# A change to a kernel

A Trainium2 kernel in Tile for eight cores. Each change is traced through the code before it is run; then its result is given, and at the end why.

## The inputs

From the reference program:

~~~python
kernel_name = 'mk_cond_resid_d1_seqx_r2_73e926'
_drawn_inputs = setup_float32
def setup_float32(seed: int=0):
    np.random.seed(seed)
    _w = jnp.asarray
    def _rec_inputs():
        import jax
        import jax.numpy as jnp
        _rk = jax.random.key(0)
        x = 0.0001044 + 1 * jax.random.normal(jax.random.fold_in(_rk, 1), (16, 512, 512), jnp.float32)
        _lenS = 512 - jax.random.randint(jax.random.fold_in(_rk, 7), (16,), 0, max(1, 512 // 4) + 1, jnp.int32)
        _lenS2 = 512 - jax.random.randint(jax.random.fold_in(_rk, 8), (16,), 0, max(1, 512 // 4) + 1, jnp.int32)
        cond_1024 = 0.00141218 + 0.997886 * jax.random.normal(jax.random.fold_in(_rk, 11), (16, 512), jnp.float32)
        return (x, cond_1024)
    x, cond_1024 = _rec_inputs()
    def _L0_cond_setup():
        import jax, jax.numpy as jnp
        import numpy as np
        B, T, C = (64, 256, 512)
        key = jax.random.key(0)
        ks = jax.random.split(key, 17)
        s_in = 1.0 / np.sqrt(C)
        def lin(kw, kb, fan_in):
            s = 1.0 / np.sqrt(fan_in)
            W = jax.random.uniform(kw, (C, fan_in), jnp.float32, -s, s)
            b = jax.random.uniform(kb, (C,), jnp.float32, -s, s)
            return (W, b)
        Wxz, bxz = lin(ks[0], ks[1], C)
        Whz, bhz = lin(ks[2], ks[3], C)
        Wxr, bxr = lin(ks[4], ks[5], C)
        Whr, bhr = lin(ks[6], ks[7], C)
        Wxh, bxh = lin(ks[8], ks[9], C)
        Whh, bhh = lin(ks[10], ks[11], C)
        Whq, bhq = lin(ks[12], ks[13], C)
        X = jax.random.normal(ks[14], (B, T, C), jnp.float32)
        h0 = jax.random.normal(ks[15], (B, C), jnp.float32)
        return {'X': X, 'h0': h0, 'Wxz': Wxz, 'bxz': bxz, 'Whz': Whz, 'bhz': bhz, 'Wxr': Wxr, 'bxr': bxr, 'Whr': Whr, 'bhr': bhr, 'Wxh': Wxh, 'bxh': bxh, 'Whh': Whh, 'bhh': bhh, 'Whq': Whq, 'bhq': bhq}
    _L0_cond_all = _L0_cond_setup()
    _L0_cond_in = {k: v for k, v in _L0_cond_all.items() if k in ('Wxz', 'bxz', 'Whz', 'bhz', 'Wxr', 'bxr', 'Whr', 'bhr', 'Wxh', 'bxh', 'Whh', 'bhh', 'Whq', 'bhq')}
    del _L0_cond_all
    return {'x': x, 'cond_1024': cond_1024, 'L0_cond_Wxz': _L0_cond_in['Wxz'], 'L0_cond_bxz': _L0_cond_in['bxz'], 'L0_cond_Whz': _L0_cond_in['Whz'], 'L0_cond_bhz': _L0_cond_in['bhz'], 'L0_cond_Wxr': _L0_cond_in['Wxr'], 'L0_cond_bxr': _L0_cond_in['bxr'], 'L0_cond_Whr': _L0_cond_in['Whr'], 'L0_cond_bhr': _L0_cond_in['bhr'], 'L0_cond_Wxh': _L0_cond_in['Wxh'], 'L0_cond_bxh': _L0_cond_in['bxh'], 'L0_cond_Whh': _L0_cond_in['Whh'], 'L0_cond_bhh': _L0_cond_in['bhh'], 'L0_cond_Whq': _L0_cond_in['Whq'], 'L0_cond_bhq': _L0_cond_in['bhq']}
def setup_float32(seed=0):
    import zlib
    import numpy as np
    out = dict(_drawn_inputs(seed))
    spreads = {}
    factors = {'cond_1024': 3.353,
     'L0_cond_bxz': 22.801,
     'L0_cond_Whz': 4.098,
     'L0_cond_bhz': 24.378,
     'L0_cond_Wxr': 8.0,
     'L0_cond_bxr': 200.0,
     'L0_cond_Whr': 8.0,
     'L0_cond_bhr': 200.0,
     'L0_cond_bxh': 4.701,
     'L0_cond_bhh': 4.614}
    for name, (base, spread) in spreads.items():
        noise = np.random.default_rng([zlib.crc32(name.encode()), seed]).standard_normal(out[name].shape)
        drawn = base * np.exp(spread * noise) if base else spread * noise
        out[name] = jnp.asarray(drawn.astype(out[name].dtype))
    for name, factor in factors.items():
        out[name] = (out[name] * factor).astype(out[name].dtype)
    return out
def setup_inputs():
    return {k: jnp.asarray(v).astype(jnp.bfloat16) for k, v in setup_float32(0).items()}
~~~

## The kernel

This version passes the check below.

~~~python
from concourse import bass, mybir
import concourse.tile as tile
BF = mybir.dt.bfloat16
F32 = mybir.dt.float32
AF = mybir.ActivationFunctionType
ALU = mybir.AluOpType
T, C = 512, 512
S = 12
L = 40
W = 32
M = W + L
NB = 2
NC = S * NB
G = 5
NT = L // G
ROWS = G * NC
GS = [5, 5, 5, 5, 5, 5, 5, 4, 1]
G0 = [sum(GS[:i]) for i in range(len(GS))]
NG = len(GS)
P = "L0_cond_"
GATES = ("r", "z", "h")
TOL2 = 2.0 ** -14
def input_shard_spec():
    ax = ("core_a", "core_b", "hbm")
    return {"x": (ax, None, None), "cond_1024": (ax, None)}
def kernel(tc, ins, outs):
    nc = tc.nc
    x, cond, out = ins["x"], ins["cond_1024"], outs[0]
    XB = T * C
    def rows_of(t, b, t0, n):
        return bass.AP(t, b * XB + t0 * C, [[L * C, S], [C, n], [1, C]])
    with (
        tc.sbuf_pool(name="const", bufs=1) as cp,
        tc.sbuf_pool(name="work", bufs=3) as wk,
        tc.sbuf_pool(name="fb", bufs=1) as fb,
        tc.sbuf_pool(name="yp", bufs=4) as yp,
        tc.psum_pool(name="ps", bufs=1) as ps,
    ):
        warm = cp.tile([128, C], BF, name="warm")
        nc.vector.memset(warm[:], 0.0)
        ident = cp.tile([128, 128], BF, name="ident")
        nc.gpsimd.memset(ident[:], 1.0)
        nc.gpsimd.affine_select(
            out=ident[:], in_=ident[:], compare_op=ALU.is_equal, fill=0.0, base=0,
            pattern=[[-1, 128]], channel_multiplier=1,
        )
        chkw = cp.tile([128, 2, 16], BF, name="chkw")
        nc.vector.memset(chkw[:, 0, :], 1.0)
        nc.vector.memset(chkw[:, 1, :], -TOL2)
        flag = cp.tile([16, 32], BF, name="flag")
        nc.vector.memset(flag[:], 0.0)
        flags = cp.tile([16, 8, 32], BF, name="flags")
        seen = cp.tile([128, 4, NC], BF, name="seen")
        seen2 = cp.tile([128, 4, NC], BF, name="seen2")
        fail = cp.tile([1, 1], mybir.dt.int32, name="fail")
        TAGS = ["pr0", "pr1", "pz", "ph0", "ph1", "q0", "q1", "q2"]
        Q = ["q0", "q1", "q2"]
        rot = [0, 0]
        def ps_any(shape, dt, q=False):
            tags = Q if q else TAGS
            tag = tags[rot[q] % len(tags)]
            rot[q] += 1
            return ps.tile(shape, dt, tag=tag, name="pst")
        xn = [cp.tile([128, C], BF, name=f"xn{i}") for i in range(2)]
        small = {g: cp.tile([16 if g == "r" else 8, 128], BF, name="small_" + g) for g in GATES}
        wnat = {}
        wT = {n: cp.tile([128, 4, C], BF, name="wT_" + n) for n in ("Wxr", "Wxz", "Wxh", "Whr", "Whz", "Whh", "Whq")}
        xTT = cp.tile([128, 4, NB, T], BF, name="xTT")
        def load_x(eng, i):
            for b in range(NB):
                eng.dma_start(out=xn[i][60 * b:60 * b + 60, :], in_=rows_of(x, b, G * i, G))
        def load_w(n):
            if n not in ("Wxr", "Wxz"):
                nc.sync.dma_start_transpose(out=wT[n][:], in_=ins[P + n][:, :])
                return
            t = cp.tile([128, 4, C], BF, name="wn_" + n)
            src = ins[P + n].rearrange("(a p) c -> p a c", p=128)
            if n == "Wxr":
                for a in (0, 2):
                    nc.sync.dma_start(out=t[:, a:a + 2, :], in_=src[:, a:a + 2, :])
            else:
                nc.sync.dma_start(out=t[:], in_=src)
            wnat[n] = t
        def load_small(eng, g, n, row):
            src = cond.rearrange("b (a p) -> b a p", p=128) if n == "cond" else ins[P + n].rearrange("(a p) -> a p", p=128)
            eng.dma_start(out=small[g][row:row + (8 if n == "cond" else 4), :], in_=src)
        load_w("Wxr")
        load_x(nc.sync, 0)
        load_x(nc.sync, 1)
        load_small(nc.scalar, "r", "bxr", 0)
        load_small(nc.scalar, "r", "bhr", 4)
        load_small(nc.gpsimd, "r", "cond", 8)
        for g in ("z", "h"):
            load_small(nc.gpsimd, g, "bx" + g, 0)
            load_small(nc.gpsimd, g, "bh" + g, 4)
        for n in ("Wxz", "Wxh", "Whr", "Whz", "Whh"):
            load_w(n)
        for b in range(NB):
            nc.sync.dma_start_transpose(out=xTT[:, :, b, :], in_=x[b, :, :])
        load_w("Whq")
        def keep_warm(n):
            wps = ps_any([128, C], F32, q=True)
            for i in range(n):
                nc.tensor.matmul(wps[:], warm[:, 0:128], warm[:], start=True, stop=True)
        keep_warm(7)
        junk = cp.tile([128, 8], BF, name="junk")
        nc.scalar.activation(junk[:], warm[:, 0:8], AF.Sigmoid)
        comb = cp.tile([16, 12], BF, name="comb")
        nc.gpsimd.memset(comb[:], 0.0)
        for hi, base in ((12, -4), (4, 0)):
            nc.gpsimd.affine_select(
                out=comb[:, 0:hi], in_=comb[:, 0:hi], compare_op=ALU.not_equal, fill=1.0, base=base,
                pattern=[[-1, hi]], channel_multiplier=1,
            )
        xy = cp.tile([128, NG + 1, C], BF, name="xy")
        bq = cp.tile([128, C], BF, name="bq")
        nc.sync.dma_start(out=bq[:], in_=bass.AP(ins[P + "bhq"], 0, [[0, 128], [1, C]]))
        for b in range(NB):
            nc.sync.dma_start(out=xy[W * b:W * b + W, NG, :], in_=x[b, 0:W, :])
        for g, n in enumerate(GS):
            for j in range(n):
                nc.sync.dma_start(
                    out=xy[NC * j:NC * j + NC, g, :],
                    in_=bass.AP(x, (W + G0[g] + j) * C, [[XB, NB], [L * C, S], [1, C]]),
                )
        for g in [NG] + list(range(NG)):
            r = NC * GS[g] if g < NG else NB * W
            nc.gpsimd.tensor_tensor(xy[0:r, g, :], xy[0:r, g, :], bq[0:r, :], op=ALU.add)
        def evac(o, i, eng):
            if eng == "act":
                nc.scalar.activation(o, i, AF.Copy)
            else:
                nc.vector.tensor_copy(o, i)
        def trans_w_split(n):
            tiles = [ps_any([128, C], BF) for q in range(4)]
            for lo in (0, 2):
                for q in range(4):
                    for a in (lo, lo + 1):
                        nc.tensor.transpose(tiles[q][:, 128 * a:128 * a + 128], wnat[n][:, a, 128 * q:128 * q + 128], ident[:])
                    if lo:
                        evac(wT[n][:, q, :], tiles[q][:], "act" if q % 2 else "dve")
        def trans_w(n):
            for q in range(4):
                p2 = ps_any([128, C], BF)
                for a in range(4):
                    nc.tensor.transpose(p2[:, 128 * a:128 * a + 128], wnat[n][:, a, 128 * q:128 * q + 128], ident[:])
                evac(wT[n][:, q, :], p2[:], "act" if q % 2 else "dve")
        xT = {}
        def trans_x(i):
            xT[i] = cp.tile([128, 4, ROWS], BF, name=f"xT{i}")
            p2 = ps_any([128, 4, 128], BF)
            for k in range(4):
                nc.tensor.transpose(p2[:, k, 0:ROWS], xn[i][0:ROWS, 128 * k:128 * k + 128], ident[0:ROWS, 0:ROWS])
            return lambda eng="act": evac(xT[i][:], p2[:, :, 0:ROWS], eng)
        xp = {g: cp.tile([128, L, 4, NB, S + 1], BF, name="xp_" + g) for g in GATES}
        bias = cp.tile([128, 3, 4], F32, name="bias")
        def proj2(g, m, i):
            fins = [proj(g, m + d, i) for d in range(2)]
            return lambda eng="act": [f(e) for f, e in zip(fins, ("act", "dve"))]
        def proj(g, m, i, q=True):
            gi = GATES.index(g)
            n = "Wx" + g
            if i < NT:
                pp = ps_any([128, G, NB, S], F32, q=q)
                if i in xT:
                    mv = lambda k: xT[i][:, k, :].rearrange("p (b k j) -> p j b k", k=S, j=G)
                else:
                    mv = lambda k: xTT[:, k, :, 0:S * L].rearrange("p b (k c) -> p c b k", k=S)[:, G * i:G * i + G]
                o = xp[g][:, G * i:G * i + G, m, :, 0:S]
            else:
                pp = ps_any([128, W, NB], F32, q=q)
                mv = lambda k: xTT[:, k, :, S * L:T].rearrange("p b j -> p j b")
                o = xp[g][:, 0:W, m, :, S]
            src = pp[:]
            for k in range(4):
                nc.tensor.matmul(pp[:], wT[n][:, k, 128 * m:128 * m + 128], mv(k), start=(k == 0), stop=(k == 3))
            def fin(eng="act"):
                if eng == "act":
                    nc.scalar.activation(o, src, AF.Identity, bias=bias[:, gi, m:m + 1])
                else:
                    nc.vector.tensor_scalar(o, src, bias[:, gi, m:m + 1], None, op0=ALU.add)
            return fin
        rows_g = [NC * n for n in GS] + [NB * W]
        hist = [cp.tile([128, 4, 128], BF, name=f"hist{g}") for g in range(NG + 1)]
        for g in range(NG + 1):
            nc.gpsimd.memset(hist[g][:, :, rows_g[g]:128], 0.0)
        early = [cp.tile([128, 2, W, NC], BF, name=f"early{h}") for h in range(2)]
        recv = [cp.tile([rows_g[g], 8, C], BF, name=f"recv{g}") for g in range(NG + 1)]
        yt = {}
        def y_part(g, q4):
            sl = slice(128 * q4, 128 * q4 + 128)
            if q4 == 0:
                yt[g] = yp.tile([rows_g[g], C], BF, tag="y", name="y")
            py = ps_any([128, 128], F32, q=True)
            for k in range(4):
                nc.tensor.matmul(py[:], hist[g][:, k, :], wT["Whq"][:, k, sl], start=(k == 0), stop=(k == 3))
            def fin(eng="act"):
                r = rows_g[g]
                nc.vector.tensor_tensor(yt[g][:, sl], py[0:r, :], xy[0:r, g, sl], op=ALU.add)
                if q4 == 3:
                    send_y(g)
            return fin
        tail = []
        def send_y(g):
            rc = recv[g]
            sem = cc.sems[g]
            inc = cc.remote_dma_broadcast_einops(rc[:], yt[g][:], remote_sem=sem, repeat="R p f -> S p R f")
            cc.wait_inc(sem, inc, acquire=[rc[:]])
            if g < NG:
                parts = [(NC * j + S * b, S, b * XB + (W + G0[g] + j) * C, L * C) for j in range(GS[g]) for b in range(NB)]
            else:
                parts = [(W * b, W, b * XB, C) for b in range(NB)]
            for i, (p0, n, off, step) in enumerate(parts):
                if NG - 2 <= g < NG and i % 2:
                    tail.append((off, step, p0, n, rc))
                    continue
                nc.sync.dma_start(out=bass.AP(out, off, [[step, n], [NB * XB, 8], [1, C]]), in_=rc[p0:p0 + n, :, :])
        fill = []
        for i in range(2, NT + 1):
            if i < NT:
                units = [(3 if i == 2 else 0, G * i, proj, (g, m, i)) for g in GATES for m in range(4)]
            else:
                units = [(0, G * i, proj, (g, m, i)) for g in GATES for m in range(4)]
            fill += units
        for g in [NG] + list(range(NG)):
            t = W if g == NG else W + G0[g] + GS[g]
            for q4 in range(4):
                fill.append((t, 2 * M, y_part, (g, q4)))
        def take(j):
            if fill and fill[0][0] <= j:
                f = fill.pop(0)
                assert j + 1 < f[1], (j, f[1], f[3])
                return f[2](*f[3])
            return None
        def late(j):
            return any(2 * (f[1] - 2 - j) < n + 1 for n, f in enumerate(fill))
        st = {}
        def xin(j, g, h):
            c, off = (j, 0) if j < L else (j - L, 1)
            return xp[g][:, c, 2 * h:2 * h + 2, :, off:off + S]
        def seed(j, g):
            if g == "z":
                t = ps.tile([128, 4, NC], F32, tag="pz", name="pz")
                c, off = (j, 0) if j < L else (j - L, 1)
                nc.tensor.matmul(
                    t[:].rearrange("p m (b k) -> p m b k", b=NB), ident[:], xp[g][:, c, :, :, off:off + S],
                    start=True, stop=False,
                )
                st[g] = t
                return
            tiles = [ps.tile([128, 2, NC], F32, tag=f"p{g}{h}", name="p" + g) for h in range(2)]
            for h in range(2):
                nc.tensor.matmul(tiles[h][:].rearrange("p m (b k) -> p m b k", b=NB), ident[:], xin(j, g, h), start=True, stop=False)
            st[g] = tiles
        def mms(pt2, n, ms, kh, src, last=False):
            for m in ms:
                for k in range(2):
                    nc.tensor.matmul(
                        pt2[m // 2][:, m % 2, :],
                        wT[n][:, 2 * kh + k, 128 * m:128 * m + 128], src[:, k, :],
                        start=False, stop=(last and k == 1 and m % 2 == 1),
                    )
        def half(tag, name):
            return [wk.tile([128, 2, NC], BF, tag=f"{tag}{h}", name=name) for h in range(2)]
        LO, HI = (0, 1), (2, 3)
        def step(j, H, hooks=(None, None, None)):
            pr = st["r"]
            if hooks[0]:
                hooks[0]()
                seed(j, "r")
                pr = st["r"]
                mms(pr, "Whr", LO, 0, H[0])
                mms(pr, "Whr", LO, 1, H[1], last=True)
            elif st["mode"] == "three":
                mms(pr, "Whr", LO, 0, H[0])
                mms(pr, "Whr", LO, 1, H[1], last=True)
            elif st["mode"] == "full":
                mms(pr, "Whr", LO, 0, st["A"][0])
                mms(pr, "Whr", LO, 1, st["A"][1], last=True)
            else:
                mms(pr, "Whr", LO, 1, st["A"][1])
                mms(pr, "Whr", LO, 0, H[0], last=True)
            mms(pr, "Whr", HI, 0, H[0])
            mms(pr, "Whr", HI, 1, H[1], last=True)
            R, RH = half("R", "R"), half("RH", "RH")
            for h in range(2):
                nc.scalar.activation(R[h][:], pr[h][:], AF.Sigmoid)
            for h in range(2):
                nc.vector.tensor_tensor(RH[h][:], R[h][:], H[h], op=ALU.mult)
            if hooks[1]:
                hooks[1]()
                seed(j, "z")
            pz = st["z"]
            for kh in range(2):
                for m in range(4):
                    for k in range(2):
                        nc.tensor.matmul(
                            pz[:, m, :], wT["Whz"][:, 2 * kh + k, 128 * m:128 * m + 128], H[kh][:, k, :],
                            start=False, stop=(kh == 1 and m == 3 and k == 1),
                        )
            Z = wk.tile([128, 4, NC], BF, tag="Z", name="Z")
            Zc = wk.tile([128, 4, NC], BF, tag="Zc", name="Zc")
            ZH = half("ZH", "ZH")
            nc.scalar.activation(Z[:], pz[:], AF.Sigmoid)
            nc.scalar.activation(Zc[:], pz[:], AF.Sigmoid, scale=-1.0)
            for h in range(2):
                nc.vector.tensor_tensor(ZH[h][:], Z[:, 2 * h:2 * h + 2, :], H[h], op=ALU.mult)
            if hooks[2]:
                hooks[2]()
                seed(j, "h")
            ph = st["h"]
            mms(ph, "Whh", LO, 0, RH[0])
            mms(ph, "Whh", HI, 0, RH[0])
            mms(ph, "Whh", LO, 1, RH[1], last=True)
            mms(ph, "Whh", HI, 1, RH[1], last=True)
            more = j + 1 < M
            if more:
                seed(j + 1, "r")
            f1 = take(j)
            ready = sum(f[0] <= j for f in fill)
            two = ready and (j < L or ready > 5 or j >= M - 6)
            three = two and ready > 1 and late(j)
            full = not two
            st["mode"] = "three" if three else "two" if two else "full"
            if not f1 and more:
                keep_warm(1)
            f3 = take(j) if three else None
            if more:
                seed(j + 1, "z")
                if full:
                    mms(st["r"], "Whr", LO, 0, ZH[0])
                if not three:
                    mms(st["r"], "Whr", LO, 1, ZH[1])
            TT, A = half("T", "T"), half("A", "A")
            for h in range(2):
                nc.scalar.activation(TT[h][:], ph[h][:], AF.Tanh)
            if j < W:
                Hn = [early[h][:, :, j, :] for h in range(2)]
            else:
                g = max(i for i in range(NG) if G0[i] <= j - W)
                c0 = NC * (j - W - G0[g])
                Hn = [hist[g][:, 2 * h:2 * h + 2, c0:c0 + NC] for h in range(2)]
            for h in range(2):
                nc.vector.tensor_tensor(A[h][:], TT[h][:], Zc[:, 2 * h:2 * h + 2, :], op=ALU.mult)
            for h in range(2):
                nc.vector.tensor_tensor(Hn[h], A[h][:], ZH[h][:], op=ALU.add)
            st["A"] = A
            f2 = take(j) if two else None
            if more:
                seed(j + 1, "h")
            if f1:
                f1()
            if f2:
                f2("act")
            if f3:
                f3("dve")
            if j == W - 1:
                for h in range(2):
                    for b in range(NB):
                        nc.gpsimd.tensor_copy(hist[NG][:, 2 * h:2 * h + 2, W * b:W * b + W], early[h][:, :, :, S * b])
                for h in range(2):
                    nc.gpsimd.tensor_copy(seen[:, 2 * h:2 * h + 2, :], Hn[h])
                nc.gpsimd.tensor_tensor(seen2[:], seen[:], seen[:], op=ALU.mult)
            return Hn
        def bk(ap):
            return ap.rearrange("p a (b k) -> p a b k", b=NB)
        def square_diff(end, start):
            d = fb.tile([128, 4, NB, S - 1], BF, tag="chk_d", name="chk_d")
            d2 = fb.tile([128, 4, NB, S - 1], BF, tag="chk_d2", name="chk_d2")
            for h in range(2):
                sl = slice(2 * h, 2 * h + 2)
                nc.vector.tensor_tensor(d[:, sl], bk(end[h])[:, :, :, 0:S - 1], bk(start[:, sl, :])[:, :, :, 1:S], op=ALU.subtract)
            nc.vector.tensor_tensor(d2[:], d[:], d[:], op=ALU.mult)
            return d2
        def weigh(d2, start2):
            pv = ps_any([16, NB, S - 1], F32, q=True)
            for a in range(4):
                nc.tensor.matmul(pv[:], chkw[:, 0, :], d2[:, a], start=(a == 0), stop=False)
            for a in range(4):
                nc.tensor.matmul(pv[:], chkw[:, 1, :], bk(start2[:])[:, a, :, 1:S], start=False, stop=(a == 3))
            return pv
        def failed(pv, o):
            ok = fb.tile([16, NB * (S - 1)], F32, tag="chk_ok", name="chk_ok")
            al = fb.tile([16, 1], F32, tag="chk_al", name="chk_al")
            nc.vector.tensor_scalar(ok[:], pv[:].rearrange("p b k -> p (b k)"), 0.0, None, op0=ALU.is_le)
            nc.vector.tensor_reduce(al[:], ok[:], axis=mybir.AxisListType.X, op=ALU.min)
            nc.vector.tensor_scalar(o, al[0:o.shape[0], :], -1.0, 1.0, op0=ALU.mult, op1=ALU.add)
        with tc.collective(
            replica_groups=[list(range(8))], sems=NG + 2,
            shared_outs=[r[:, :, :] for r in recv] + [flags[:]],
        ) as cc:
            E = mybir.EngineType
            with tc.manual_schedule(engines={E.PE, E.Activation, E.DVE, E.Pool}):
                trans_w_split("Wxr")
                trans_x(0)("act")
                trans_x(1)("act")
                keep_warm(2)
                pt = ps_any([128, 12], F32)
                nc.tensor.matmul(pt[:], small["r"][:], comb[:], start=True, stop=True)
                nc.vector.tensor_copy(bias[:, 0, :], pt[:, 0:4])
                H = [t[:] for t in half("H", "H0")]
                for h in range(2):
                    nc.vector.memset(H[h], 0.0)
                    nc.vector.tensor_copy(
                        H[h][:, :, 0:NC:S].rearrange("p a b -> p b a"),
                        pt[:, 4:12].rearrange("p (b a) -> p b a", b=NB)[:, :, 2 * h:2 * h + 2],
                    )
                def proj_all(g, i):
                    for m in range(4):
                        proj(g, m, i, q=False)("act" if m % 2 else "dve")
                def bias_of(gi):
                    pt = ps_any([128, 4], F32)
                    nc.tensor.matmul(pt[:], small[GATES[gi]][:], comb[0:8, 0:4], start=True, stop=True)
                    nc.vector.tensor_copy(bias[:, gi, :], pt[:])
                proj_all("r", 0)
                proj_all("r", 1)
                trans_w("Wxz")
                bias_of(1)
                bias_of(2)
                proj_all("z", 0)
                proj_all("h", 0)
                st["r"] = None
                H = step(0, H, [lambda: None, lambda: (proj_all("z", 1), proj_all("h", 1)), lambda: keep_warm(1)])
                for j in range(1, M):
                    H = step(j, H)
                d2 = square_diff(H, seen)
                f = fill.pop(0)
                fin = f[2](*f[3])
                pv = weigh(d2, seen2)
                fin("act")
                failed(pv, flag[:, 0:1])
                inc = cc.remote_dma_broadcast_einops(flags[:], flag[:], remote_sem=cc.sems[NG + 1], repeat="R p f -> S p R f")
                cc.wait_inc(cc.sems[NG + 1], inc, acquire=[flags[:]])
                n = 0
                while fill:
                    n += 1
                    f = fill.pop(0)
                    f[2](*f[3])("act" if n % 2 else "dve")
                for off, step_, p0, n, rc in tail:
                    nc.gpsimd.dma_start(out=bass.AP(out, off, [[step_, n], [NB * XB, 8], [1, C]]), in_=rc[p0:p0 + n, :, :])
        any_f = fb.tile([1, 1], F32, tag="any_f", name="any_f")
        nc.vector.tensor_reduce(any_f[:], flags[0:1, :, 0], axis=mybir.AxisListType.X, op=ALU.max)
        nc.vector.tensor_copy(fail[:], any_f[:])
        redo = nc.values_load(fail[0:1, 0:1], min_val=0, max_val=1)
        with tc.If(redo > 0):
            FH = [fb.tile([128, 2, L * NC], BF, tag=f"FH{h}", name="FH") for h in range(2)]
            Fs = cp.tile([128, 4, NC], BF, name="Fs")
            Fe = cp.tile([128, 4, NC], BF, name="Fe")
            St = cp.tile([128, 4, NC], BF, name="St")
            St2 = cp.tile([128, 4, NC], BF, name="St2")
            X3 = cp.tile([128, 3, 4, NB, S], BF, name="X3")
            for h in range(2):
                nc.vector.tensor_copy(Fe[:, 2 * h:2 * h + 2, :], H[h])
            def fstep(c, off, hj):
                for gi, g in enumerate(GATES):
                    nc.vector.tensor_copy(X3[:, gi], xp[g][:, bass.ds(c, 1), :, :, off:off + S].rearrange("p o m b k -> p (o m) b k"))
                acc = {}
                def gate(g, n, tag, src):
                    t = ps.tile([128, 4, NC], F32, tag=tag, name="f" + g)
                    nc.tensor.matmul(
                        t[:].rearrange("p m (b k) -> p m b k", b=NB), ident[:], X3[:, GATES.index(g)], start=True, stop=False,
                    )
                    for m in range(4):
                        for k in range(4):
                            nc.tensor.matmul(
                                t[:, m, :], wT[n][:, k, 128 * m:128 * m + 128], src[:, k, :],
                                start=False, stop=(m == 3 and k == 3),
                            )
                    return t
                new = {n: fb.tile([128, 4, NC], BF, tag="f" + n, name="f" + n) for n in ("R", "RH", "Zf", "Zcf", "ZHf", "Tf", "Af")}
                pr = gate("r", "Whr", "pr0", Fs)
                nc.scalar.activation(new["R"][:], pr[:], AF.Sigmoid)
                nc.vector.tensor_tensor(new["RH"][:], new["R"][:], Fs[:], op=ALU.mult)
                pz = gate("z", "Whz", "pz", Fs)
                nc.scalar.activation(new["Zf"][:], pz[:], AF.Sigmoid)
                nc.scalar.activation(new["Zcf"][:], pz[:], AF.Sigmoid, scale=-1.0)
                nc.vector.tensor_tensor(new["ZHf"][:], new["Zf"][:], Fs[:], op=ALU.mult)
                ph = gate("h", "Whh", "ph0", new["RH"])
                nc.scalar.activation(new["Tf"][:], ph[:], AF.Tanh)
                nc.vector.tensor_tensor(new["Af"][:], new["Tf"][:], new["Zcf"][:], op=ALU.mult)
                nc.vector.tensor_tensor(Fs[:], new["Af"][:], new["ZHf"][:], op=ALU.add)
                for h in range(2):
                    nc.vector.tensor_copy(FH[h][:, :, bass.ds(hj * NC, NC)], Fs[:, 2 * h:2 * h + 2, :])
            with tc.For_i(0, S - 1, 1):
                again = nc.values_load(fail[0:1, 0:1], min_val=0, max_val=1)
                with tc.If(again > 0):
                    nc.vector.tensor_copy(bk(Fs[:])[:, :, :, 0], bk(seen[:])[:, :, :, 0])
                    nc.vector.tensor_copy(bk(Fs[:])[:, :, :, 1:S], bk(Fe[:])[:, :, :, 0:S - 1])
                    nc.vector.tensor_copy(St[:], Fs[:])
                    nc.vector.tensor_tensor(St2[:], St[:], St[:], op=ALU.mult)
                    with tc.For_i(0, L - W, 1) as i:
                        fstep(i + W, 0, i)
                    with tc.For_i(0, W, 1) as i:
                        fstep(i, 1, i + (L - W))
                    nc.vector.tensor_copy(Fe[:], Fs[:])
                    bad = fb.tile([1, 1], F32, tag="bad", name="bad")
                    failed(weigh(square_diff([Fe[:, 0:2, :], Fe[:, 2:4, :]], St), St2), bad[:])
                    nc.vector.tensor_copy(fail[:], bad[:])
            with tc.collective(
                replica_groups=[list(range(8))], sems=NG, shared_outs=[recv[g][:, :, :] for g in range(NG)],
            ) as cc:
                for g in range(NG):
                    rows, c0 = rows_g[g], NC * G0[g]
                    py = ps.tile([128, C], F32, tag="q0", name="fy")
                    for k in range(4):
                        nc.tensor.matmul(
                            py[0:rows, :], FH[k // 2][:, k % 2, c0:c0 + rows], wT["Whq"][:, k, :], start=(k == 0), stop=(k == 3),
                        )
                    yt[g] = yp.tile([rows, C], BF, tag="y", name="y")
                    nc.vector.tensor_tensor(yt[g][:], py[0:rows, :], xy[0:rows, g, :], op=ALU.add)
                    send_y(g)
                for off, step_, p0, n, rc in tail[len(tail) // 2:]:
                    nc.gpsimd.dma_start(out=bass.AP(out, off, [[step_, n], [NB * XB, 8], [1, C]]), in_=rc[p0:p0 + n, :, :])
~~~

## The check

Each version is built for the chip and then run in the instruction-level simulator with its race detector on. The run must end, and the outputs must be finite and agree with the reference within bounds. A version can fail by a data race, a semaphore race, a deadlock, NaN or inf, wrong values, a read of memory that it has not written, or a refusal by the build. The simulator fills memory that was never written with NaN and refuses most reads of bytes that still belong to an earlier tile. Tile gives a tile its slot at its first write; tiles of one tag take their slots in the order in which the code first writes them, while other ready work may be reordered; a deadlock over slots is found when the kernel is built.

## Change 1, to the kernel above

~~~diff
--- before.py
+++ after.py
@@ -19,6 +19,8 @@
 NG = len(GS)
 P = "L0_cond_"
 GATES = ("r", "z", "h")
+NX = 3
+BX = 2 * GS[0]
 TOL2 = 2.0 ** -14
 def input_shard_spec():
     ax = ("core_a", "core_b", "hbm")
@@ -192,8 +194,9 @@
             if q4 == 0:
                 yt[g] = yp.tile([rows_g[g], C], BF, tag="y", name="y")
             py = ps_any([128, 128], F32, q=True)
+            src = st["hist"][g]
             for k in range(4):
-                nc.tensor.matmul(py[:], hist[g][:, k, :], wT["Whq"][:, k, sl], start=(k == 0), stop=(k == 3))
+                nc.tensor.matmul(py[:], src[:, k, :], wT["Whq"][:, k, sl], start=(k == 0), stop=(k == 3))
             def fin(eng="act"):
                 r = rows_g[g]
                 nc.vector.tensor_tensor(yt[g][:, sl], py[0:r, :], xy[0:r, g, sl], op=ALU.add)
@@ -234,7 +237,7 @@
             return None
         def late(j):
             return any(2 * (f[1] - 2 - j) < n + 1 for n, f in enumerate(fill))
-        st = {}
+        st = {"hist": hist}
         def xin(j, g, h):
             c, off = (j, 0) if j < L else (j - L, 1)
             return xp[g][:, c, 2 * h:2 * h + 2, :, off:off + S]
@@ -263,7 +266,7 @@
         def half(tag, name):
             return [wk.tile([128, 2, NC], BF, tag=f"{tag}{h}", name=name) for h in range(2)]
         LO, HI = (0, 1), (2, 3)
-        def step(j, H, hooks=(None, None, None)):
+        def step(j, H, hooks=(None, None, None), end=M):
             pr = st["r"]
             if hooks[0]:
                 hooks[0]()
@@ -313,7 +316,7 @@
             mms(ph, "Whh", HI, 0, RH[0])
             mms(ph, "Whh", LO, 1, RH[1], last=True)
             mms(ph, "Whh", HI, 1, RH[1], last=True)
-            more = j + 1 < M
+            more = j + 1 < end
             if more:
                 seed(j + 1, "r")
             f1 = take(j)
@@ -339,7 +342,7 @@
             else:
                 g = max(i for i in range(NG) if G0[i] <= j - W)
                 c0 = NC * (j - W - G0[g])
-                Hn = [hist[g][:, 2 * h:2 * h + 2, c0:c0 + NC] for h in range(2)]
+                Hn = [st["hist"][g][:, 2 * h:2 * h + 2, c0:c0 + NC] for h in range(2)]
             for h in range(2):
                 nc.vector.tensor_tensor(A[h][:], TT[h][:], Zc[:, 2 * h:2 * h + 2, :], op=ALU.mult)
             for h in range(2):
@@ -364,12 +367,12 @@
             return Hn
         def bk(ap):
             return ap.rearrange("p a (b k) -> p a b k", b=NB)
-        def square_diff(end, start):
+        def square_diff(new, e0, start):
             d = fb.tile([128, 4, NB, S - 1], BF, tag="chk_d", name="chk_d")
             d2 = fb.tile([128, 4, NB, S - 1], BF, tag="chk_d2", name="chk_d2")
             for h in range(2):
                 sl = slice(2 * h, 2 * h + 2)
-                nc.vector.tensor_tensor(d[:, sl], bk(end[h])[:, :, :, 0:S - 1], bk(start[:, sl, :])[:, :, :, 1:S], op=ALU.subtract)
+                nc.vector.tensor_tensor(d[:, sl], bk(new[h])[:, :, :, e0:e0 + S - 1], bk(start[:, sl, :])[:, :, :, 1:S], op=ALU.subtract)
             nc.vector.tensor_tensor(d2[:], d[:], d[:], op=ALU.mult)
             return d2
         def weigh(d2, start2):
@@ -385,12 +388,32 @@
             nc.vector.tensor_scalar(ok[:], pv[:].rearrange("p b k -> p (b k)"), 0.0, None, op0=ALU.is_le)
             nc.vector.tensor_reduce(al[:], ok[:], axis=mybir.AxisListType.X, op=ALU.min)
             nc.vector.tensor_scalar(o, al[0:o.shape[0], :], -1.0, 1.0, op0=ALU.mult, op1=ALU.add)
+        def settle(new, e0, start, start2):
+            d2 = square_diff(new, e0, start)
+            f = fill.pop(0)
+            fin = f[2](*f[3])
+            pv = weigh(d2, start2)
+            fin("act")
+            failed(pv, flag[:, 0:1])
+            inc = cc.remote_dma_broadcast_einops(flags[:], flag[:], remote_sem=cc.sems[NG + 1], repeat="R p f -> S p R f")
+            cc.wait_inc(cc.sems[NG + 1], inc, acquire=[flags[:]])
+            n = 0
+            while fill:
+                n += 1
+                f = fill.pop(0)
+                f[2](*f[3])("act" if n % 2 else "dve")
+        def any_failed():
+            any_f = fb.tile([1, 1], F32, tag="any_f", name="any_f")
+            nc.vector.tensor_reduce(any_f[:], flags[0:1, :, 0], axis=mybir.AxisListType.X, op=ALU.max)
+            nc.vector.tensor_copy(fail[:], any_f[:])
+            return nc.values_load(fail[0:1, 0:1], min_val=0, max_val=1)
+        E = mybir.EngineType
+        ENG = {E.PE, E.Activation, E.DVE, E.Pool}
         with tc.collective(
             replica_groups=[list(range(8))], sems=NG + 2,
             shared_outs=[r[:, :, :] for r in recv] + [flags[:]],
         ) as cc:
-            E = mybir.EngineType
-            with tc.manual_schedule(engines={E.PE, E.Activation, E.DVE, E.Pool}):
+            with tc.manual_schedule(engines=ENG):
                 trans_w_split("Wxr")
                 trans_x(0)("act")
                 trans_x(1)("act")
@@ -423,26 +446,45 @@
                 H = step(0, H, [lambda: None, lambda: (proj_all("z", 1), proj_all("h", 1)), lambda: keep_warm(1)])
                 for j in range(1, M):
                     H = step(j, H)
-                d2 = square_diff(H, seen)
-                f = fill.pop(0)
-                fin = f[2](*f[3])
-                pv = weigh(d2, seen2)
-                fin("act")
-                failed(pv, flag[:, 0:1])
-                inc = cc.remote_dma_broadcast_einops(flags[:], flag[:], remote_sem=cc.sems[NG + 1], repeat="R p f -> S p R f")
-                cc.wait_inc(cc.sems[NG + 1], inc, acquire=[flags[:]])
-                n = 0
-                while fill:
-                    n += 1
-                    f = fill.pop(0)
-                    f[2](*f[3])("act" if n % 2 else "dve")
+                settle(H, 0, seen[:], seen2)
                 for off, step_, p0, n, rc in tail:
                     nc.gpsimd.dma_start(out=bass.AP(out, off, [[step_, n], [NB * XB, 8], [1, C]]), in_=rc[p0:p0 + n, :, :])
-        any_f = fb.tile([1, 1], F32, tag="any_f", name="any_f")
-        nc.vector.tensor_reduce(any_f[:], flags[0:1, :, 0], axis=mybir.AxisListType.X, op=ALU.max)
-        nc.vector.tensor_copy(fail[:], any_f[:])
-        redo = nc.values_load(fail[0:1, 0:1], min_val=0, max_val=1)
-        with tc.If(redo > 0):
+        Hend = H
+        own = [cp.tile([128, 4, 128], BF, name=f"own{i}") for i in range(2)]
+        def run_on(x):
+            nonlocal H, cc
+            gs = (2 * x, 2 * x + 1)
+            j0 = W + BX * x
+            with tc.collective(
+                replica_groups=[list(range(8))], sems=NG + 2, shared_outs=[recv[g][:, :, :] for g in gs] + [flags[:]],
+            ) as cc:
+                with tc.manual_schedule(engines=ENG):
+                    keep_warm(4)
+                    st["hist"] = {g: own[g % 2] for g in gs}
+                    if x == 0:
+                        for t in own:
+                            nc.gpsimd.memset(t[:, :, BX * NC // 2:128], 0.0)
+                        Hs = [fb.tile([128, 2, NC], BF, tag=f"Hs{h}", name="Hs") for h in range(2)]
+                        for h in range(2):
+                            nc.vector.tensor_copy(bk(Hs[h][:])[:, :, :, 0], bk(seen[:, 2 * h:2 * h + 2, :])[:, :, :, 0])
+                            nc.vector.tensor_copy(bk(Hs[h][:])[:, :, :, 1:S], bk(Hend[h])[:, :, :, 0:S - 1])
+                        H = [t[:] for t in Hs]
+                    old = hist[gs[1]][:, :, NC * (GS[0] - 1):NC * GS[0]]
+                    old2 = fb.tile([128, 4, NC], BF, tag="old2", name="old2")
+                    nc.gpsimd.tensor_tensor(old2[:], old, old, op=ALU.mult)
+                    for n, g in enumerate(gs):
+                        fill.extend((j0 + GS[0] * (n + 1), 2 * M, y_part, (g, q4)) for q4 in range(4))
+                    H = step(j0, H, [lambda: None] * 3, end=j0 + BX)
+                    for j in range(j0 + 1, j0 + BX):
+                        H = step(j, H, end=j0 + BX)
+                    settle(H, 1, old, old2)
+            with tc.If(any_failed() > 0):
+                if x + 1 < NX:
+                    run_on(x + 1)
+                else:
+                    rerun()
+        def rerun():
+            nonlocal cc
             FH = [fb.tile([128, 2, L * NC], BF, tag=f"FH{h}", name="FH") for h in range(2)]
             Fs = cp.tile([128, 4, NC], BF, name="Fs")
             Fe = cp.tile([128, 4, NC], BF, name="Fe")
@@ -450,7 +492,7 @@
             St2 = cp.tile([128, 4, NC], BF, name="St2")
             X3 = cp.tile([128, 3, 4, NB, S], BF, name="X3")
             for h in range(2):
-                nc.vector.tensor_copy(Fe[:, 2 * h:2 * h + 2, :], H[h])
+                nc.vector.tensor_copy(Fe[:, 2 * h:2 * h + 2, :], Hend[h])
             def fstep(c, off, hj):
                 for gi, g in enumerate(GATES):
                     nc.vector.tensor_copy(X3[:, gi], xp[g][:, bass.ds(c, 1), :, :, off:off + S].rearrange("p o m b k -> p (o m) b k"))
@@ -494,7 +536,7 @@
                         fstep(i, 1, i + (L - W))
                     nc.vector.tensor_copy(Fe[:], Fs[:])
                     bad = fb.tile([1, 1], F32, tag="bad", name="bad")
-                    failed(weigh(square_diff([Fe[:, 0:2, :], Fe[:, 2:4, :]], St), St2), bad[:])
+                    failed(weigh(square_diff([Fe[:, 0:2, :], Fe[:, 2:4, :]], 0, St[:]), St2), bad[:])
                     nc.vector.tensor_copy(fail[:], bad[:])
             with tc.collective(
                 replica_groups=[list(range(8))], sems=NG, shared_outs=[recv[g][:, :, :] for g in range(NG)],
@@ -511,3 +553,5 @@
                     send_y(g)
                 for off, step_, p0, n, rc in tail[len(tail) // 2:]:
                     nc.gpsimd.dma_start(out=bass.AP(out, off, [[step_, n], [NB * XB, 8], [1, C]]), in_=rc[p0:p0 + n, :, :])
+        with tc.If(any_failed() > 0):
+            run_on(0)
~~~

### Trace

1. The diff, hunk by hunk.
- Constants `NX = 3`, `BX = 2 * GS[0]` = 10.
- `y_part` reads `st["hist"][g]`; `st` starts with `hist`.
- `step` gains `end=M`: it governs `more`, and `Hn` goes through `st["hist"]`.
- `square_diff(new, e0, start)` takes a chunk offset and an AP.
- `settle` and `any_failed` hold the old closing code; `ENG` moves up.
- New tiles: `own0`, `own1` [128,4,128] BF in `cp`; `Hs0`, `Hs1`, `old2` in `fb`.
- `run_on(x)`: a collective (11 sems; two `recv` plus `flags` shared), ten steps, `settle`, a nested `If`.
- `rerun`: the old branch body, with `Hend` in place of `H`.

2. Is the unconditional part the same work? At the first call `st["hist"]` is `hist`, `end` is M = 72, and `settle(H, 0, seen[:], seen2)` gives `bk(new[h])[:, :, :, 0:11]` against `bk(start[:, sl, :])[:, :, :, 1:12]`, as before. `seen[:]` is an AP and takes a second slice. The order pop, `weigh`, `fin("act")`, `failed`, broadcast, `wait_inc`, drain of `fill`, then the `tail` loop is unchanged. Moving `E` above the collective emits nothing. No wait was removed.

3. Names. `send_y` reads `cc` of `kernel`. `run_on` and `rerun` both declare `nonlocal cc`, so `with ... as cc` rebinds that cell and `cc.sems[g]` belongs to the open collective. `H` is also nonlocal in `run_on`, which rebinds it in the step loop. `rerun` is defined before the final `run_on(0)` is called. `n` in `run_on` is local. No unbound name appears.

4. Space. Bytes per partition, main tiles: warm 1024, ident 256, chkw 64, flag 64, flags 512, seen pair 384, xn 2048, small 768, wT 28672, xTT 8192, wn 8192, junk and comb 40, xy 10240, bq 1024, xT 1920, xp 3×8320 = 24960, bias 48, hist 10240, early 6144, recv 10×8192 = 81920, Fs/Fe/St/St2 768, X3 576, fail 4. That is 188060. FH adds 7680, `wk` 3456 + 1152 = 4608, `yp` 4096, and the other `fb` tiles 1344 + 352 + 88 + 12 = 1796: 206240. New: own 2048, Hs 192, old2 192, giving 208672. The usable space is about 208 KiB (about 212,800 bytes), so about 4,100 bytes remain. Rounding each small tile up to 32 bytes costs a few hundred at most. It fits. PSUM still has eight one-bank tags.

5. What does `run_on(0)` compute? `seen` is the state after j = 31, chunk k at time 40k+31. `Hend` is chunk k after j = 71, time 40k+71 = 40(k+1)+31. `Hs[k] = Hend[k-1]` for k = 1..11 and `Hs[0] = seen[0]`: the right state for continuing at j0 = 32. All 24 columns of each `Hs` are written by the two copies, 0 and 1:S in each batch. Continuation uses `xp[:, 32]` at offset 0 up to j = 39, then c = 0, 1 at offset 1 for j = 40, 41. These are the inputs the first pass used.

6. Is each `own` column written before `y_part` reads 128 of them? `BX * NC // 2` = 120, so the memset covers 120:128. Steps 32..36 choose g = 0 and write c0 = 0, 24, 48, 72, 96 of `own[0]`; 37..41 do so for `own[1]`. The four g = 0 entries have t = 37; `take(37)` runs in step 37, after step 36 wrote columns 96:120. With j < 40, step 37 takes two and step 38 takes two. At the end of step 41 the g = 1 entries (t = 42) are still queued, so `fill.pop(0)` in `settle` has four. For x = 1, t = 47: steps 47, 48, 49, 50 take one each, since `two` needs j < 40, six ready or j >= 66. Four with t = 52 remain. x = 2 repeats this at 57..60. The assertion `j + 1 < 144` holds and `late` is false.

7. Reuse of `own` at x = 1. `H` is then `own[1][:, :, 96:120]`. Step 42 reads it and writes `own[0][:, :, 0:24]`; `own[1]` columns 96:120 are next written in step 51. The old g = 0 matmuls on `own[0]` precede in the code, and Tile tracks that write after read. `hist` is never overwritten, so `old = hist[gs[1]][:, :, 96:120]` (hist1, 3, 5, all five-step groups) stays the first-pass state at j = 41, 51, 61. A suspicion was that `old` might be compared with the wrong chunk: `e0 = 1` gives 1:12 against 1:12, same time and same chunk. This closes.

8. PSUM on entry to `step(j0, ...)`. The hooks are three non-empty lambdas, so each gate is seeded in this step: `start=True` over its tile, then accumulation. `pr0`, `pr1`, `ph0`, `ph1` and `pz` each have their own bank. At the last step `more` is false, so no group is left open, and `st["mode"]` or `st["A"]` from the main run is not read because `hooks[0]` takes the first branch. `keep_warm(4)` uses a q bank with `warm`, written at the start.

9. Operands. `old2` is gpsimd SBUF to SBUF. `Hs` copies are VectorE on SBUF. No new gpsimd operand is in PSUM, and every new AP keeps partitions in dim 0. The `bk` views are 4-D with at most three free dims, the form already used.

10. `flag` and `flags` are reused. `failed` rewrites `flag[:, 0:1]` in `run_on` after an earlier broadcast read it, and peers rewrite `flags` after `any_failed` read it. The first is a tracked dependency of a Tile tile. The second rests on `shared_outs=[...] + [flags[:]]` of the new collective, whose ready signals peers wait for. `yt` and `recv` have the same need between the collectives. The collective's inner lines are not printed.

11. Do the cores diverge? Each `If` on `any_failed()` tests a max over all eight `flags` entries, so all cores take the same branch there and the nested collectives match. Each nested `If` stands after its collective has closed. Semaphores: 11 + 3×11 + 9 = 53 even if all are kept apart, against the 256 on the core, of which some are reserved.

12. `tail`: `run_on` sends only g = 0..5, and `NG - 2` is 7, so nothing is appended. The first pass appended 4 + 1 = 5, `rerun` appends 5 more, and `tail[len(tail) // 2:]` is the second five. `rerun` recomputes groups 0 to 8 from `seen` and `Hend`, with `fail` still 1 on entry.

13. Is stopping early valid? If the continued states agree with the old ones at j = 41, all later old outputs and `Hend` stand within the tolerance, and groups 0 and 1 have been resent. Otherwise 10 more steps run, and at last `rerun`.

14. Weighing. No fault was found. The riskiest new access is the matmul read of all 128 columns of `own`, closed by the memset of 120:128 and the five `Hn` writes. What remains uncertain is a manually scheduled collective inside nested `If` blocks, on which the Trainium skill does not say, and the register cost. The forecast is a pass.

Verdict before the run: it passes the check (chance of passing: 75 in 100).

### Result

The version passed the check.

## Why change 1 passed

A near version deadlocked:

~~~text
concourse.bass_interp.DeadlockException: Deadlock detected!
Tile own_8861 (needed by I-8863, InstMemset from kernel.py::464) is waiting for a slot of tag 'own1' of pool 'fb' (bufs=1); all of that tag's slots are held by own_7808.
If the tiles on a line above must be live at the same time, raise bufs= for their tag or give some of them another tag.
Core 0, ins I-8865, InstTensorTensor from kernel.py::474 deadlocked waiting for instruction I-8863, InstMemset from kernel.py::464 to start in instruction I-8865
Core 0, ins I-9439, InstTensorTensor from kernel.py::349 deadlocked waiting for instruction I-9438, InstTensorTensor from kernel.py::349 to start in instruction I-9439
[cut]
~~~

From that version to this one:

~~~diff
--- before.py
+++ after.py
@@ -451,4 +451,5 @@
                     nc.gpsimd.dma_start(out=bass.AP(out, off, [[step_, n], [NB * XB, 8], [1, C]]), in_=rc[p0:p0 + n, :, :])
         Hend = H
+        own = [cp.tile([128, 4, 128], BF, name=f"own{i}") for i in range(2)]
         def run_on(x):
             nonlocal H, cc
@@ -460,9 +461,8 @@
                 with tc.manual_schedule(engines=ENG):
                     keep_warm(4)
-                    own = {g: fb.tile([128, 4, 128], BF, tag=f"own{g % 2}", name="own") for g in gs}
-                    for g in gs:
-                        nc.gpsimd.memset(own[g][:, :, rows_g[g]:128], 0.0)
-                    st["hist"] = own
+                    st["hist"] = {g: own[g % 2] for g in gs}
                     if x == 0:
+                        for t in own:
+                            nc.gpsimd.memset(t[:, :, BX * NC // 2:128], 0.0)
                         Hs = [fb.tile([128, 2, NC], BF, tag=f"Hs{h}", name="Hs") for h in range(2)]
                         for h in range(2):
~~~

The easiest place to break was the state carried from one `run_on` into the next. After step 41, `H` views columns 96:120 of the `own1` buffer, and step 42, in the nested call, still reads it.

The near version allocated inside every call, with `tag=f"own{g % 2}"` in `fb` (`bufs=1`). At the next call its memset on `own1`, I-8863, needed the one slot, while the message says "all of that tag's slots are held by own_7808". The last reads of the old tile, through `H` in the first step of that call, come after that memset in the code. The next Pool instruction, I-8865 (`old2`), waited behind it.

The message does not print why those reads could not release the tile first. Likely the tile outlives the nested `If`, which is scheduled as one unit. It does not name the value of `x` either; x = 1 is likely.

Here `own = [cp.tile(...)]` is made once, before `run_on`, and `{g: own[g % 2] for g in gs}` reuses it, so no second tile asks for a slot. The reuse is ordinary dependencies: step 42 reads `H`, and `own[1]` columns 96:120 are rewritten only in step 51. Columns 120:128 are cleared once, under `x == 0`, and never written again.

The deciding rule, from the code and the message: a tag with one slot cannot take a new tile while the old one must stay live.

On a chip. No chip run of this version is shown, and a pass in the simulator leaves that open.

The trace in hindsight. The forecast was right. Step 7 decided most of it: `H` lies in `own[1]` columns 96:120, read in step 42 and rewritten in step 51. Its write-after-read remark was about the g = 0 matmuls on `own[0]`, and it did not ask about slots, so the near version's deadlock was not considered; step 14 named the 128-column read as riskiest instead.

The space total of 208672 bytes and the 53 semaphores recount.

Step 14's doubt about a collective inside nested `If` blocks is settled as far as building goes. Step 10 rested on unprinted collective lines. Whether the simulator entered `run_on` is not shown, so its values and the reuse of `flags` are not shown to have been run.

To carry over. When a body is repeated inside nested `If` blocks and passes a view of its tile to the next copy, check whether that copy allocates the same tag. With `bufs=1` the new tile's first write can wait on a tile whose readers come later, whereas one tile allocated outside needs only ordinary dependencies.
